# A change to a kernel

A Trainium2 kernel in raw Bass. Each change is traced through the code before it is run; then its result is given, and at the end why.

## The inputs

From the reference program:

~~~python
kernel_name = 'mk_vit_tower_cls_d1_tok_img1024_r4_c0a0ec'
~~~

The reference program's inputs, by name, type and shape:

~~~text
x: float32 [128, 3, 64, 64]
cls_tok: float32 [1, 1, 256]
L0_tok_W: float32 [256, 768]
L0_tok_b: float32 [256]
L0_tok_pos_emb: float32 [16, 256]
L0_attn_wq: float32 [256, 256]
L0_attn_wk_a: float32 [64, 256]
L0_attn_wk_b: float32 [256, 64]
L0_attn_wv_a: float32 [64, 256]
L0_attn_wv_b: float32 [256, 64]
L0_attn_wo: float32 [256, 256]
L0_ffn_Wq: float32 [256, 1024]
L0_ffn_bq: float32 [1024]
L0_ffn_Wk: float32 [256, 1024]
L0_ffn_bk: float32 [1024]
L0_ffn_Wv: float32 [256, 1024]
L0_ffn_bv: float32 [1024]
L0_ffn_Wr: float32 [256, 16]
L0_ffn_br: float32 [16]
L0_ffn_Wo: float32 [256, 256]
L0_ffn_bo: float32 [256]
~~~

## The kernel

This version passes the check below. Parts that the changes do not touch are left out, as marked.

~~~python
from contextlib import ExitStack
import concourse.bass as bass
from concourse import mybir
ALU = mybir.AluOpType
ACT = mybir.ActivationFunctionType
AX_X = mybir.AxisListType.X
F32 = mybir.dt.float32
F16 = mybir.dt.float16
I32 = mybir.dt.int32
P = 128
B = 128
D = 256
KT = D // P
NPATCH = 16
NTOK = NPATCH + 1
# ... lines 16 to 19 left out
NSLOT = 4
EPS = 1e-5
BANK = 512
QROW = 32
IPG = P // QROW
NGRP = B // IPG
CHUNKS = [[0]] + [[4 * c + 1 + i for i in range(4)] for c in range(NPATCH // 4)]
UG = 2
UI = UG * IPG
# ... lines 29 to 31 left out
TP = IPG
NTILE = (B * NSLOT + NE * (TP - 1)) // TP
GR = 7
GU = 2 * GR
PU = GU * TP
NV = NTILE // GU
NPAIR = NTILE * TP
assert NV * GU == NTILE
TCOL = TP * NTOK
# ... lines 41 to 47 left out
XS, WS = 16.0, 64.0
# ... lines 49 to 52 left out
for _name, _n in (("ident", P), ("own_head", HH), ("even", 1), ("odd", 1), ("eps", 1), ("eps_scaled", 1), ("cos", D), ("sin", D),
                  ("before", P), ("one", P), ("tri", NE * NE), ("tile_starts", B // TP), ("pair", NPAIR),
                  ("row", 1), ("slot", NSLOT * NE), ("br", NE)):
# ... lines 56 to 60 left out
def free(ap, *dims):
    return bass.AP(ap.tensor, ap.offset, [tuple(ap.ap[0])] + [tuple(d) for d in dims])
def flat(ap):
    return ap.rearrange("p a b -> p (a b)")
def build(nc, a, out, pair_rows):
    with ExitStack() as ctx:
        wsplit = nc.dram_tensor("wsplit", (NE, P, WHEAD), F16, kind="Internal").ap()
        def sb(name, cols, dt=F32):
            return ctx.enter_context(nc.sbuf_tensor(name, [P, cols], dt))
        def sem(name):
            return ctx.enter_context(nc.semaphore(name))
# ... lines 72 to 79 left out
        _bd_words = GU * TCOL
        bd_odd = r1[:, _bd:_bd + _bd_words].bitcast(F16).rearrange("p (x g n) -> p x g n", x=2, g=GU)
        _xg = KT * 2 * PU * QROW
# ... lines 83 to 86 left out
        og = r1[:, _og:_og + NSLOT * NTOK * HD2].rearrange("p (s n) -> p s n", s=NSLOT)
# ... lines 88 to 111 left out
        k2 = r3[:, _k2:_k2 + GU * TCOL].bitcast(F16).rearrange("p (u n) -> p u n", u=2)
        _k2l = _k2 + GU * TCOL
        k2l = r3[:, _k2l:_k2l + GU * TCOL].bitcast(F16).rearrange("p (u n) -> p u n", u=2)
        k2l32 = r3[:, _k2l:_k2l + GU * TCOL]
        _pT = _k2l + GU * TCOL
        p2Tx = r3[:, _pT:_pT + 2 * GU * QROW].bitcast(F16).rearrange("p (u x g q) -> p u x g q", u=2, x=2, g=GU)
# ... lines 118 to 125 left out
        bvT = sb("bvT", KT * NSLOT * NE)[:, :].rearrange("p (k e) -> p k e", k=KT)
        pick_row = sb("pick_row", NE)
        quad = sb("quad", IPG)
# ... lines 129 to 137 left out
        pairs_of = sb("pairs_of", NPAIR, F16)
# ... lines 139 to 154 left out
        mv = sb("mv", 2 * NTOK * 2)[:, :].rearrange("p (n s) -> p n s", s=2)
        sd = sb("sd", 2 * NTOK)
        rstd = sb("rstd", 2 * NTOK)
        shift = sb("shift", NTOK)
        xs = sb("xs", 2 * D)[:, :].rearrange("p (u d) -> p u d", u=2)
        mx = sb("mx", 2 * 32)[:, :].rearrange("p (u b) -> p u b", u=2)
        rs = sb("rs", 2 * 32)[:, :].rearrange("p (u b) -> p u b", u=2)
        rinv = sb("rinv", 2 * 32)[:, :].rearrange("p (u b) -> p u b", u=2)
        odd_part = sb("odd_part", 2 * 136)[:, :].rearrange("p (f n) -> p f n", f=2)
        msumT = sb("msumT", KT * P)[:, :].rearrange("p (k n) -> p k n", k=KT)
# ... lines 165 to 170 stand in the diff
            return ps[:, i * BANK + lo:i * BANK + hi]
        def const(name):
            lo, hi = CONSTS[name]
            return cst[:, lo:hi]
        ident = const("ident")
        ld = {n: sem(f"ld_{n}") for n in
              ("tokw", "x0_0", "x0_1", "x0_2", "x0_3", "x1", "x2", "x3", "cst", "cst_rest", "cls", "pos0", "pos1", "tokb", "wq", "wlat", "wk",
               "late", "w0", "w1", "w2", "w3", "b", "bv")}
        head_in = [sem(f"head_in{s}") for s in range(6)]
        w_stored = sem("w_stored")
# ... lines 181 to 195 left out
        bd_ready = sem("bd_ready")
        bd_last = sem("bd_last")
# ... lines 198 to 246 left out
        msum_done = sem("msum_done")
        msum_ready = sem("msum_ready")
        logits_done = sem("logits_done")
        nmax_ready = sem("nmax_ready")
        rexp_done = sem("rexp_done")
        route = sem("route")
        mask_ready = sem("mask_ready")
        ranks_done = sem("ranks_done")
        compared = sem("compared")
        head_col = sem("head_col")
        head_row = sem("head_row")
# ... lines 258 to 263 stand in the diff
        fill_act = sem("fill_act")
        fill_dve = sem("fill_dve")
        qk_done = sem("qk_done")
        q2_ready = sem("q2_ready")
        q2_low = sem("q2_low")
        k2_ready = sem("k2_ready")
        k2_low = sem("k2_low")
        k2_twice = sem("k2_twice")
        v2_low = sem("v2_low")
        pT_high = sem("pT_high")
        pT_low = sem("pT_low")
# ... lines 275 to 282 left out
        pv2_done = sem("pv2_done")
        o2_ready = sem("o2_ready")
        o2_stored = [sem(f"o2_stored{i}") for i in range(2)]
        og_ready = [sem(f"og_ready{s}") for s in range(NSLOT)]
        og2_dve = sem("og2_dve")
        og2_act = sem("og2_act")
        og_turned = sem("og_turned")
        ogT_high = sem("ogT_high")
        ogT_ready = sem("ogT_ready")
        wo2_high = sem("wo2_high")
        wo2_split = sem("wo2_split")
# ... lines 294 to 299 stand in the diff
        HALF_PROJ = NPROJ // 2
        SPREAD = TCOL // 16 * 16
        def rows_of(v, first, rows, lo=0, n=GU):
            return bass.AP(pair_rows.tensor, (v * PU + IPG * lo) * PITCH + first * HD2,
                           [(HD2, rows), (IPG * PITCH, n), (1, HD2)])
        def stores(i):
            return 32 * (len(range(i, NV, 2)) + (i == (NV - 1) % 2))
        LATE = 5 * 16
        FIRST_PART = 3
        ACT_STORES = 4
        def slot_of(t):
# ... lines 311 to 319 left out
        def bd_of(v):
            return bd_odd if v % 2 else bd_even
        def xg_of(v):
            return (xg_odd if v // 2 % 2 else xg_even)[:, :, PU * QROW * (v % 2):]
        def fill_bank(at):
            return at % 4 if at < NFILL else at % 2
        def turn_bank(k, i):
            return i % 2 if k else i
        def turned_heads(k, i, x):
            lo, n = P * BATCHES[i][0], P * len(BATCHES[i])
            return ogT1[:, i % 2, x, 0:n] if k else ogT0[:, x, lo:lo + n]
# ... lines 331 to 336 stand in the diff
        FILLS = []
        for u in range(0, NV, 2):
            FILLS += [(u, 2, (k,), first, 4) for k in range(2 * KT) for first in range(0, NTOK - 1, 4)]
            FILLS += [(u, 2, tuple(range(2 * KT)), NTOK - 1, 1)]
        ON_ACT = [at % 3 != 1 for at in range(NFILL)]
        IN_SLOT = {}
        for v in range(NV - 2):
            for f, on_act in enumerate(SLOT_ON_ACT):
                IN_SLOT[v, f] = [len(ON_ACT)]
                ON_ACT.append(on_act)
                if f == EXTRA and v % 2 == 0:
# ... lines 348 to 356 left out
        def fill_ends(at):
            u, units, ks, first, n = FILLS[at]
            if len(ks) > 1:
                return (free(xg_of(u)[:, 0, first:], (2 * PU * QROW, len(ks)), (QROW, PU * units)),
                        free(bank(fill_bank(at)), (PU * units, len(ks)), (1, PU * units)))
            return (free(xg_of(u)[:, ks[0], first:], (QROW, PU * units), (1, n)),
                    free(bank(fill_bank(at)), (1, PU * units), (PU * units, n)))
        block = ctx.enter_context(nc.Block())
        @block.sync
        def _(sp):
# ... lines 367 to 397 left out
            for s in range(NSLOT):
# ... lines 399 to 417 left out
            def weights_of(words, g):
                head = (words[g // PACKED] >> (HEAD_BITS * (g % PACKED))) % NE
                return split_rows[bass.ds(head * (P * WHEAD), P * WHEAD)].rearrange("(p n) -> p n", p=P)
# ... lines 421 to 426 left out
            def store_rows(v):
                sp.wait_ge(o2_ready, 2 * (v + 1))
                sp.dma_start(rows_of(v, 0, SPREAD), o2[0:SPREAD, v % 2]).then_inc(o2_stored[v % 2], 16)
                sp.dma_start(rows_of(v, SPREAD, TCOL - SPREAD), o2[SPREAD:TCOL, v % 2]).then_inc(o2_stored[v % 2], 16)
# ... lines 431 to 438 left out
            for lo in (0, GR):
                sp.wait_ge(o2_ready, 2 * (NV - 1) + lo // GR + 1)
                sp.dma_start(rows_of(NV - 1, 0, SPREAD, lo, GR), o2[0:SPREAD, (NV - 1) % 2, lo:lo + GR])\
                    .then_inc(o2_stored[(NV - 1) % 2], 16)
# ... lines 443 to 448 left out
        def _(pool):
# ... lines 450 to 458 left out
            def bias(n):
                pool.tensor_tensor(h[:, n, :], h[:, n, :], tokb[:, :], ALU.add).then_inc(hb_ready, 1)
            def rotate(w, i):
                pool.tensor_tensor(w[:, 0, :], w[:, 0, :], const("cos"), ALU.mult).then_inc(turning, 1)
                pool.tensor_tensor(w[:, 1, :], w[:, 1, :], const("sin"), ALU.mult).then_inc(turning, 1)
                pool.wait_ge(turning, 2 * i + 2)
                pool.tensor_tensor(w[:, 0, :], w[:, 0, :], w[:, 1, :], ALU.add).then_inc(rotated, 1)
# ... lines 466 to 477 left out
            def expand(u):
                if u >= 2:
                    pool.wait_ge(s_done, u - 1)
                pool.tensor_tensor(
                    free(kx[:, u % 2, 0, :], (ROWH, UI), (NTOK, HH), (1, NTOK)),
                    free(kr[:, 0, UI * NTOK * u:], (NTOK, UI), (0, HH), (1, NTOK)),
                    free(const("own_head"), (0, UI), (1, HH), (0, NTOK)), ALU.mult).then_inc(kx0_ready, 1)
            def normalise(u):
                pool.wait_ge(rinv_ready, u + 1)
                pool.tensor_tensor(p1[:, u % 2, :, 0:NTOK], p1[:, u % 2, :, 0:NTOK],
                                   free(rinv[:, u % 2, :], (1, 32), (0, NTOK)), ALU.mult).then_inc(norm_done, 1)
# ... lines 489 to 504 left out
            def clear_gaps(u):
                pool.memset(free(xg_even[:, 0, PU * QROW * u + NTOK:], (2 * PU * QROW, 2 * KT), (QROW, PU), (1, 1)),
                            0.0).then_inc(xg_clear, 1)
                pool.memset(free(xg_even32[:, PU * QROW // 2 * u + NTOK // 2 + 1:], (PU * QROW, 2 * KT), (QROW // 2, PU),
                                 (1, QROW // 2 - NTOK // 2 - 1)), 0.0).then_inc(xg_clear, 1)
            def clear_odd_gaps(k):
                pool.memset(free(xg_odd[:, k, NTOK:], (QROW, 4 * PU), (1, 1)), 0.0).then_inc(xg_clear, 1)
                pool.memset(free(xg_odd32[:, PU * QROW * k + NTOK // 2 + 1:], (QROW // 2, 4 * PU),
                                 (1, QROW // 2 - NTOK // 2 - 1)), 0.0).then_inc(xg_clear, 1)
            gaps = (QROW, 2 * GU * IPG), (1, QROW - NTOK)
# ... lines 515 to 521 left out
            def add_bias(n):
                pool.tensor_tensor(h[:, n, :], h[:, n, :], bo[:, :], ALU.add).then_inc(hbo_ready, 1)
            def biased(v):
                return min(NTOK, max(0, 2 * (v - 1)))
            def keys_twice(v, r):
# ... lines 527 to 534 left out
                elif (v, r) == (NV - 1, 1):
                    pool.wait_ge(pT_high, NV - 1)
                elif r == 1:
                    pool.wait_ge(bd_ready, 4 * (v - 1) + 1)
                elif biased(v):
                    pool.wait_ge(hbo_ready, biased(v))
                else:
                    pool.wait_ge(bd_ready, 4 * (v - 1))
                lo, n = GR * TCOL * r, GR * TCOL
                pool.tensor_copy(k2[0:HD2, v % 2, lo:lo + n], k2[HD2:P, v % 2, lo:lo + n]).then_inc(k2_twice, 1)
            def split_high(v):
                pool.wait_ge(k2_twice, min(2 * v + 3, 2 * NV))
                pool.wait_ge(p2T_ready, v + 1)
                if v >= 2:
                    pool.wait_ge(bd_ready, 4 * (v - 1))
                pool.tensor_copy(free(p2Tx[:, v % 2, 0], (QROW, GU), (1, NTOK)),
                                 free(p2T[:, v % 2], (QROW, GU), (1, NTOK))).then_inc(pT_high, 1)
            def split_low(v):
                if v == NV - 2:
                    pool.wait_ge(k2_twice, 2 * NV)
                pool.wait_ge(pT_high, v + 1)
                pool.tensor_tensor(free(p2Tx[:, v % 2, 1], (QROW, GU), (1, NTOK)),
                                   free(p2T[:, v % 2], (QROW, GU), (1, NTOK)),
                                   free(p2Tx[:, v % 2, 0], (QROW, GU), (1, NTOK)), ALU.subtract).then_inc(pT_low, 1)
            def block_diagonal(v, r, x):
                pool.wait_ge(pT_low if x else pT_high, v + 1)
                if v >= 2:
                    pool.wait_ge(pv2_done, 2 * (v - 2) + r + 1)
# ... lines 563 to 568 stand in the diff
                if v >= 1:
# ... lines 570 to 575 stand in the diff
                    clear_odd_gaps(KT)
                if v >= 1:
                    pool.wait_ge(k2_twice, 2 * v + 2)
                    block_diagonal(v - 1, 0, 1)
                    block_diagonal(v - 1, 1, 0)
                    block_diagonal(v - 1, 1, 1)
                if v == 1:
                    pool.wait_ge(bo_ready, 1)
                for n in range(biased(v), biased(v + 1)):
                    add_bias(n)
                keys_twice(v + 1, 0)
            split_high(NV - 2)
            keys_twice(NV - 1, 1)
            split_low(NV - 2)
# ... lines 590 to 608 stand in the diff
                i = (turned_pairs(c - 1) if c else 0) + k
                act.wait_ge(xn_turned, i + 1)
                if c >= 2:
                    act.wait_ge(proj_in, 4 * (c - 2) + 2)
                    act.wait_ge(lat_in, c - 1)
                n = min(2, len(CHUNKS[c]) - 2 * k) * P
                nc.scalar.activation(free(xnT[:, c % 2, 0, 2 * P * k:], (512, KT), (1, n)),
                                     free(bank(2 + k), (256, KT), (1, n)), ACT.Copy).then_inc(xnT_ready, 1)
            def project_out(r):
                act.wait_ge(proj_in, r + 1)
                chunk = CHUNKS[r // 4]
                nc.scalar.activation(free((qr if r % 4 < 2 else kr)[:, r % 2, chunk[0]:], (1, len(chunk)), (NTOK, B)),
                                     free(bank(4 + r % 4), (P, len(chunk)), (1, P)), ACT.Copy).then_inc(proj_act, 1)
# ... lines 622 to 626 left out
            def latents_out(c):
                chunk = CHUNKS[c]
                act.wait_ge(lat_in, c + 1)
                for g in range(UG):
                    nc.scalar.activation(
                        free(lat[:, chunk[0] + P * g:], (1, len(chunk)), (QROW * UI, NU), (QROW, IPG)),
                        free(bank(2, g), (P, len(chunk)), (UI, NU), (UG, IPG)), ACT.Copy).then_inc(lat_ready, 1)
            def split_high(s):
                act.wait_ge(ld[f"w{s}"], 16)
                nc.scalar.activation(wring[:, NE // 2 * (s % 2):NE // 2 * (s % 2 + 1), s // 2, 0, :],
                                     wst[:, s, :].rearrange("p (e d) -> p e d", e=NE // 2), ACT.Copy, scale=WS)\
# ... lines 638 to 661 left out
            nc.scalar.activation(wb[:, :], braw[:, 0:P], ACT.Copy, scale=WS).then_inc(b_high, 1)
            project_out(4 * (len(CHUNKS) - 1) + 2)
            def v1_out(r):
                act.wait_ge(v_in, r + 1)
                nc.scalar.activation(free(v1[:, 2 * r, :], (1, BANK)), bank(4 + r % 4), ACT.Copy).then_inc(v_act, 1)
            def expand(u):
                if u >= 2:
                    act.wait_ge(s_done, u - 1)
                for e in range(HH):
                    lo = CONSTS["own_head"][0] + e
                    nc.scalar.activation(free(kx[:, u % 2, 1, e * NTOK:], (ROWH, UI), (1, NTOK)),
                                         free(kr[:, 1, UI * NTOK * u:], (NTOK, UI), (1, NTOK)), ACT.Copy,
                                         scale=cst[:, lo:lo + 1]).then_inc(kx1_ready, 1)
# ... lines 675 to 685 left out
            def odd_heads(u):
                act.wait_ge(pv_done, IPG * (u + 1))
                if u >= 1:
                    act.wait_ge(oT_ready, 2 * u)
                nc.scalar.activation(free(odd_part[:, 0, :], (136, 2), (NTOK, UI), (1, NTOK)),
                                     free(bank(4 + 2 * (u % 2), NTOK), (2 * NTOK, 2), (P, UI), (1, NTOK)),
                                     ACT.Copy, scale=const("odd")).then_inc(odd_ready, 1)
            for i in range(NU + 3):
                if i < NU:
                    act.wait_ge(sub_done, i + 1)
                    nc.scalar.activation(p1[:, i % 2, :, 0:NTOK], p1[:, i % 2, :, 0:NTOK], ACT.Exp,
                                         scale=HD1 ** -0.5).then_inc(exp_done, 1)
# ... lines 698 to 704 left out
            nc.scalar.activation(ident16[:, :], ident, ACT.Copy).then_inc(small, 1)
            for i in range(NTOK + 2):
                if i >= 2:
# ... lines 708 to 711 left out
                    nc.scalar.activation(xs[:, n % 2, :], h[:, n, :], ACT.Identity, bias=shift[:, n:n + 1],
                                         scale=rstd[:, NTOK + n:NTOK + n + 1]).then_inc(xs_ready, 1)
                if i < NTOK:
                    at = NTOK + i
                    act.wait_ge(mv2_ready, i + 1)
                    nc.scalar.activation(sd[:, at:at + 1], mv[:, at, 1:2], ACT.Sqrt, bias=const("eps_scaled"),
                                         scale=XS ** -2).then_inc(sd2_ready, 1)
                if i >= 2:
                    act.wait_ge(xs_ready, n + 1)
                    nc.scalar.activation(xh[:, n, :], xs[:, n % 2, :], ACT.Copy).then_inc(xh_ready, 1)
# ... lines 722 to 726 left out
            nc.scalar.activation(bv_out, bank(5, 0, D)[0:HD2], ACT.Copy).then_inc(bv_out_ready, 1)
            act.wait_ge(wo1_done, NTOK)
            def fill_out(at):
# ... lines 730 to 735 left out
                nc.scalar.activation(dst, src, ACT.Copy).then_inc(fill_act, 1)
# ... lines 737 to 741 left out
            def q_out(v, r):
# ... lines 743 to 748 left out
                nc.scalar.activation(free(q2[0:HD2, v % 2, GR * r, :], (P, GR), (QROW, IPG), (1, NTOK)),
                                     free(bank(2 + r)[0:HD2], (TCOL, GR), (NTOK, IPG), (1, NTOK)), ACT.Copy,
                                     scale=1 / (XS * WS)).then_inc(q2_ready, 1)
            def k_high(v, r):
# ... lines 753 to 756 left out
                lo, n = GR * TCOL * r, GR * TCOL
                nc.scalar.activation(k2[HD2:P, v % 2, lo:lo + n], bank(2 + r, 0, n)[HD2:P], ACT.Copy,
                                     scale=1 / (XS * WS)).then_inc(k2_ready, 1)
            def v_out(v, r):
                act.wait_ge(v2_in, 2 * v + r + 1)
                if v >= 2:
                    act.wait_ge(pv2_done, 2 * (v - 2) + r + 1)
                    act.wait_ge(v2_low, 2 * (v - 2) + r + 1)
                nc.scalar.activation(v2[:, v % 2, 0, GR * r:GR * r + GR, 0:HD2], free(bank(4), (HD2, GR), (1, HD2)), ACT.Copy,
                                     scale=1 / (XS * WS)).then_inc(v2_ready, 1)
            def pick(v):
# ... lines 768 to 770 left out
                for j in range(IPG):
                    rows = slice(QROW * j, QROW * j + QROW)
                    nc.scalar.activation(free(p2[rows, v % 2, 0, :], (GR * QROW, 2), (QROW, GR), (1, NTOK)),
                                         free(bank(5, NTOK * j)[rows], (BANK, 2), (TCOL, GR), (1, NTOK)),
                                         ACT.Copy).then_inc(picked, 1)
            def store_rows(v):
                act.wait_ge(o2_ready, 2 * (v + 1))
                act.dma_start(rows_of(v, 0, SPREAD), o2[0:SPREAD, v % 2]).then_inc(o2_stored[v % 2], 16)
                act.dma_start(rows_of(v, SPREAD, TCOL - SPREAD), o2[SPREAD:TCOL, v % 2]).then_inc(o2_stored[v % 2], 16)
            def exponent(v):
                act.wait_ge(sub2_done, v + 1)
                nc.scalar.activation(p2[:, v % 2, :, 0:NTOK], p2[:, v % 2, :, 0:NTOK], ACT.Exp,
                                     scale=HD2 ** -0.5).then_inc(exp2_done, 1)
# ... lines 784 to 786 left out
            for v in range(NV - 1):
# ... lines 788 to 797 left out
                if v == 0:
                    act.wait_ge(slots_turned, 1)
                    nc.scalar.activation(slotsT, bank(7, 0, P)[0:HD2], ACT.Copy).then_inc(slotsT_ready, 1)
                v_out(v, 0)
                fills_out(v, 3, 4, 5)
                q_out(v, 1)
                k_high(v, 1)
                fills_out(v, 6)
                fills_out(v, 7)
                v_out(v, 1)
            pick(NV - 2)
            k_high(NV - 1, 0)
            exponent(NV - 2)
            q_out(NV - 1, 0)
            k_high(NV - 1, 1)
            q_out(NV - 1, 1)
            v_out(NV - 1, 0)
            pick(NV - 1)
            exponent(NV - 1)
            v_out(NV - 1, 1)
            for x in range(2):
                act.wait_ge(pT_low if x else pT_high, NV)
                if x == 0:
                    act.wait_ge(pv2_done, 2 * (NV - 2))
                for i in range(IPG):
                    nc.scalar.activation(free(bd_of(NV - 1)[:, x, GR, NTOK * i:], (TCOL, GR), (1, NTOK)),
                                         free(p2Tx[:, (NV - 1) % 2, x, GR], (QROW, GR), (1, NTOK)), ACT.Copy,
                                         scale=quad[:, i:i + 1]).then_inc(bd_last, 1)
            act.wait_ge(ld["late"], LATE)
            nc.scalar.activation(free(wo2x[:, 0, 0, :], (1, KT * D)), free(wo2[:, 0, :], (1, KT * D)), ACT.Copy,
                                 scale=WS).then_inc(wo2_high, 1)
            for lo in (0, GR):
                act.wait_ge(o2_ready, 2 * (NV - 1) + lo // GR + 1)
                act.dma_start(rows_of(NV - 1, SPREAD, TCOL - SPREAD, lo, GR),
# ... lines 832 to 838 stand in the diff
                        .then_inc(og2_act, 1)
                for i, batch in enumerate(BATCHES):
                    e = len(BATCHES) * k + i
                    act.wait_ge(og_turned, e + 1)
                    if k == 1 and i >= 2:
                        act.wait_ge(wo2_done, BATCHES[i - 2][-1] + 1)
                    n = P * len(batch)
                    nc.scalar.activation(turned_heads(k, i, 0), bank(turn_bank(k, i), 0, n), ACT.Copy, scale=XS)\
                        .then_inc(ogT_high, 1)
        @block.vector
        def _(dve):
            dve.memset(ps[:, 0:4 * BANK], 0.0).then_inc(ps_clear, 1)
            def norm_stats(n):
                if n:
                    dve.wait_ge(embedded, n)
                    dve.wait_ge(hb_ready, n)
                    dve.tensor_tensor(h[:, n, :], bank((n - 1) % 2, 0, D), h[:, n, :], ALU.add).then_inc(h_ready, 1)
# ... lines 856 to 859 left out
            def norm_out(n):
# ... lines 861 to 866 left out
                dve.tensor_scalar(xn[:, n % 8, :], h[:, n, :], mv[:, n, 0:1], rstd[:, n:n + 1],
                                  ALU.subtract, ALU.mult).then_inc(xn_ready, 1)
# ... lines 869 to 880 left out
            def split_low(s):
                dve.wait_ge(w_high, s + 1)
                own = slice(NE // 2 * (s % 2), NE // 2 * (s % 2 + 1))
                dve.scalar_tensor_tensor(out=wring[:, own, s // 2, 1, :],
                                         in0=wst[:, s, :].rearrange("p (e d) -> p e d", e=NE // 2), scalar=WS,
                                         in1=wring[:, own, s // 2, 0, :], op0=ALU.mult, op1=ALU.subtract)\
# ... lines 887 to 912 left out
            dve.scalar_tensor_tensor(out=wb[low_rows, :], in0=braw[low_rows, 0:P], scalar=WS, in1=wb[low_rows, :],
                                     op0=ALU.mult, op1=ALU.subtract).then_inc(b_split, 1)
# ... lines 915 to 932 left out
            for i in range(NU + 3):
                if 2 <= i < NU + 2:
                    u = i - 2
                    dve.wait_ge(norm_done, u + 1)
                    if u >= 2:
                        dve.wait_ge(pv_done, IPG * (u - 1))
# ... lines 939 to 945 left out
                if 1 <= i < NU + 1:
                    u = i - 1
                    dve.wait_ge(exp_done, u + 1)
                    dve.tensor_reduce(rs[:, u % 2, :], p1[:, u % 2, :, 0:NTOK], AX_X, ALU.add).then_inc(rs_ready, 1)
# ... lines 950 to 957 left out
                if i >= 3:
                    u = i - 3
                    dve.wait_ge(odd_ready, u + 1)
                    for f in range(2):
                        dve.scalar_tensor_tensor(
# ... lines 963 to 966 left out
                            op0=ALU.mult, op1=ALU.add).then_inc(oT_ready, 1)
            dve.wait_ge(ld["cst_rest"], 16)
            dve.tensor_tensor(pick_row[:, :], ident[:, 0:NE], ident[:, QROW:QROW + NE], ALU.add).then_inc(made, 1)
            dve.tensor_reduce(quad[:, :], ident.rearrange("p (j n) -> p j n", j=IPG), AX_X, ALU.add).then_inc(made, 1)
            dve.scalar_tensor_tensor(out=head_part[:, :], in0=ident[:, 0:NE], scalar=1 / XS,
                                     in1=const("pair")[:, 0:NE], op0=ALU.mult, op1=ALU.mult).then_inc(made, 1)
            def residual(n):
                dve.wait_ge(wo1_done, n + 1)
                dve.tensor_tensor(h[:, n, :], bank(n % 4, 0, D), h[:, n, :], ALU.add).then_inc(h2_ready, 1)
# ... lines 976 to 981 left out
            def scale(n):
                dve.wait_ge(sd2_ready, n + 1)
                dve.reciprocal(rstd[:, NTOK + n:NTOK + n + 1], sd[:, NTOK + n:NTOK + n + 1]).then_inc(rstd2_ready, 1)
            def shift_of(n):
                dve.wait_ge(rstd2_ready, n + 1)
                dve.scalar_tensor_tensor(out=shift[:, n:n + 1], in0=mv[:, NTOK + n, 0:1], scalar=-1.0,
                                         in1=rstd[:, NTOK + n:NTOK + n + 1], op0=ALU.mult, op1=ALU.mult)\
                    .then_inc(shift_ready, 1)
            for n in range(NTOK + 2):
                if n < NTOK:
                    residual(n)
                if n >= 2:
                    scale(n - 2)
# ... lines 995 to 1001 left out
            dve.tensor_reduce(sd[:, 0:1], head_part[:, :], AX_X, ALU.add).then_inc(made, 1)
            dve.wait_ge(made, 4)
            dve.wait_ge(bits_placed, PACKED + 2)
            dve.tensor_scalar(head16[:, :], bit_place[:, :], sd[:, 0:1], None, ALU.mult).then_inc(made, 1)
# ... lines 1006 to 1013 left out
            over, inv, overs, at_slot = rt[:, 176:192], rt[:, 192:193], rt[:, 193:194], rt[:, 196:200]
# ... lines 1015 to 1017 left out
            hot = rt[:, 832:832 + NPAIR]
            placed = rt[:, 832 + NPAIR:832 + NPAIR + NSLOT * NE]
# ... lines 1020 to 1023 left out
            step(dve.scalar_tensor_tensor(out=logits, in0=bank(6, 0, NE), scalar=1 / (NTOK * XS),
                                          in1=const("br"), op0=ALU.mult, op1=ALU.add))
# ... lines 1026 to 1028 left out
            step(dve.tensor_scalar(dist, ex, inv, None, ALU.mult))
            step(dve.max(top[:, :], dist))
            fourth = top[:, NSLOT - 1:NSLOT]
# ... lines 1032 to 1034 left out
            step(dve.tensor_reduce(overs, over, AX_X, ALU.add))
            dve.wait_ge(compared, 2)
            step(dve.tensor_tensor_scan(taken, zeros[:, :], level, overs, ALU.add, ALU.add))
            step(dve.scalar_tensor_tensor(out=taken, in0=taken, scalar=float(NSLOT), in1=level,
                                          op0=ALU.is_le, op1=ALU.mult))
            dve.tensor_tensor(chosen, over, taken, ALU.add).then_inc(mask_ready, 1)
            dve.wait_ge(mask_ready, 1)
            step(dve.tensor_tensor_scan(taken, zeros[:, :], chosen, 0.0, ALU.add, ALU.add))
            step(dve.tensor_tensor(slot, taken, chosen, ALU.subtract))
            dve.wait_ge(ranks_done, 1)
            step(dve.tensor_scalar(count, bank(7, 0, NE), (TP - 1) / 2, QUADS, ALU.add, ALU.add))
            step(dve.tensor_tensor_scan(end, minus_quads[:, :], count, 0.0, ALU.add, ALU.add))
            step(dve.scalar_tensor_tensor(out=base, in0=end, scalar=QUADS, in1=count, op0=ALU.add, op1=ALU.subtract))
            both = ((NE, 2), (1, NE))
            step(dve.tensor_tensor(free(sq1, *both), free(base, *both), free(pick_row[:, :], (0, 2), (1, NE)), ALU.mult))
            step(dve.tensor_reduce(span, free(sq1, *both), AX_X, ALU.add))
            tile_pair = free(const("pair"), (TP, NTILE))
            step(dve.tensor_scalar(sq2[:, 0:NTILE], tile_pair, span[:, 0:1], XS, ALU.is_ge, ALU.mult))
            dve.scalar_tensor_tensor(out=tile_head[:, :], in0=tile_pair, scalar=span[:, 1:2],
                                     in1=sq2[:, 0:NTILE], op0=ALU.is_lt, op1=ALU.mult).then_inc(head_col, 1)
            dve.wait_ge(ranks_done, 2)
            step(dve.tensor_tensor(place, base, in_head, ALU.add))
            step(dve.tensor_tensor(place, place, chosen, ALU.mult))
            dve.wait_ge(head_row, 1)
            dve.tensor_copy(heads[0:1, :], bank(7, 64, 64 + WORDS * NV)[0:1]).then_inc(heads_ready, 1)
            by_slot = ((NE, NSLOT), (1, NE))
            step(dve.tensor_tensor(free(sl, *by_slot), free(slot, (0, NSLOT), (1, NE)),
                                   free(const("slot"), *by_slot), ALU.is_equal))
            step(dve.tensor_tensor(free(placed, *by_slot), free(sl, *by_slot), free(place, (0, NSLOT), (1, NE)),
                                   ALU.mult))
            step(dve.tensor_reduce(at_slot, free(placed, *by_slot), AX_X, ALU.add))
            dve.tensor_copy(idx[:, :], at_slot).then_inc(idx_ready, 1)
            def one_hot(lo, hi):
                for s in range(NSLOT):
                    if s == 0:
                        step(dve.tensor_scalar(hot[:, lo:hi], const("pair")[:, lo:hi], at_slot[:, 0:1], None,
                                               ALU.is_equal))
                    else:
                        last = s == NSLOT - 1
                        ins = dve.scalar_tensor_tensor(
                            out=pairs_of[:, lo:hi] if last else hot[:, lo:hi], in0=const("pair")[:, lo:hi],
                            scalar=at_slot[:, s:s + 1], in1=hot[:, lo:hi], op0=ALU.is_equal, op1=ALU.add)
                        if last:
# ... lines 1078 to 1080 left out
            one_hot(0, 2 * PU)
# ... lines 1082 to 1094 left out
            def q_low(v, r):
# ... lines 1096 to 1100 left out
                rows = ((P, GR), (QROW, IPG), (1, NTOK))
                dve.scalar_tensor_tensor(
                    out=free(q2[HD2:P, v % 2, GR * r, :], *rows),
                    in0=free(bank(2 + r)[0:HD2], (TCOL, GR), (NTOK, IPG), (1, NTOK)), scalar=1 / (XS * WS),
                    in1=free(q2[0:HD2, v % 2, GR * r, :], *rows), op0=ALU.mult, op1=ALU.subtract).then_inc(q2_low, 1)
            def k_low(v, r):
# ... lines 1107 to 1111 left out
                lo, n = GR * TCOL * r, GR * TCOL
                dve.scalar_tensor_tensor(
                    out=k2l[0:HD2, v % 2, lo:lo + n], in0=bank(2 + r, 0, n)[HD2:P], scalar=1 / (XS * WS),
                    in1=k2[HD2:P, v % 2, lo:lo + n], op0=ALU.mult, op1=ALU.subtract).then_inc(k2_low, 1)
            def v_low(v, r):
                dve.wait_ge(v2_ready, 2 * v + r + 1)
                if v >= 2:
                    dve.wait_ge(pv2_done, 2 * (v - 2) + r + 1)
                dve.scalar_tensor_tensor(
                    out=v2[:, v % 2, 1, GR * r:GR * r + GR, 0:HD2], in0=free(bank(4), (HD2, GR), (1, HD2)),
                    scalar=1 / (XS * WS), in1=v2[:, v % 2, 0, GR * r:GR * r + GR, 0:HD2],
                    op0=ALU.mult, op1=ALU.subtract).then_inc(v2_low, 1)
            def soft_in(v):
                dve.wait_ge(picked, IPG * (v + 1))
# ... lines 1126 to 1129 left out
            def turn(v):
# ... lines 1131 to 1133 left out
                if v >= 2:
                    dve.wait_ge(pT_low, v - 1)
                dve.transpose(free(p2T[:, v % 2], (1, GU * QROW)), free(p2[:, v % 2], (1, GU * QROW)))\
                    .then_inc(p2T_ready, 1)
            def head_out(v, r):
                at = 2 * v + r
                dve.wait_ge(pv2_done, at + 1)
                if v >= 2:
                    dve.wait_ge(o2_stored[v % 2], v // 2 * 32)
                dve.reciprocal(rinv[0:TCOL, r, 0:GR], free(bank(weigh_bank(v, r), HD2)[0:TCOL], (VCOL, GR)))\
                    .then_inc(rinv2_ready, 1)
                dve.wait_ge(rinv2_ready, at + 1)
                dve.tensor_tensor(o2[0:TCOL, v % 2, GR * r:GR * r + GR, :],
                                  free(bank(weigh_bank(v, r))[0:TCOL], (VCOL, GR), (1, HD2)),
                                  free(rinv[0:TCOL, r, :], (1, GR), (0, HD2)), ALU.mult).then_inc(o2_ready, 1)
            for at in range(NFILL):
                if not ON_ACT[at]:
                    fill_out(at)
# ... lines 1152 to 1161 stand in the diff
                k_low(v, 0)
                if v >= 1:
                    turn(v - 1)
                if v == 1:
                    dve.wait_ge(bv_done, 1)
                    dve.wait_ge(ld["late"], LATE)
                    dve.tensor_tensor(bo[:, :], bank(7, 0, D), bo[:, :], ALU.add).then_inc(bo_ready, 1)
                fills_out(v, 4, 5)
                v_low(v, 0)
                q_low(v, 0)
                q_low(v, 1)
# ... lines 1173 to 1178 left out
            soft_in(NV - 2)
            k_low(NV - 1, 0)
            turn(NV - 2)
            q_low(NV - 1, 0)
            k_low(NV - 1, 1)
            q_low(NV - 1, 1)
            head_out(NV - 3, 0)
            v_low(NV - 1, 0)
            head_out(NV - 3, 1)
            soft_in(NV - 1)
            turn(NV - 1)
            head_out(NV - 2, 0)
            v_low(NV - 1, 1)
            head_out(NV - 2, 1)
            head_out(NV - 1, 0)
            head_out(NV - 1, 1)
            dve.wait_ge(wo2_high, 1)
            dve.scalar_tensor_tensor(out=free(wo2x[:, 1, 0, :], (1, KT * D)), in0=free(wo2[:, 0, :], (1, KT * D)),
# ... lines 1197 to 1203 stand in the diff
            def low_heads(k, i):
                e = len(BATCHES) * k + i
                dve.wait_ge(ogT_high, e + 1)
                dve.scalar_tensor_tensor(out=turned_heads(k, i, 1), in0=bank(turn_bank(k, i), 0, P * len(BATCHES[i])),
                                         scalar=XS, in1=turned_heads(k, i, 0), op0=ALU.mult, op1=ALU.subtract)\
                    .then_inc(ogT_ready, 1)
            lay_out(0)
            low_heads(0, 0)
            low_heads(0, 1)
            lay_out(2)
# ... lines 1214 to 1216 left out
            for i, batch in enumerate(BATCHES):
                if i + 1 < len(BATCHES):
                    low_heads(1, i + 1)
                for n in batch:
                    dve.wait_ge(wo2_done, n + 1)
                    dve.wait_ge(hbo_ready, n + 1)
                    dve.scalar_tensor_tensor(out=h[:, n, :], in0=bank(2 + n % WO_BANKS, 0, D), scalar=1 / (XS * WS),
                                             in1=h[:, n, :], op0=ALU.mult, op1=ALU.add).then_inc(y_ready, 1)
        @block.tensor
        def _(pe):
# ... lines 1227 to 1274 left out
            def keep_awake(times):
                for i in range(times):
                    pe.matmul(bank(3), ident16[:, :], free(ident16[:, :], (0, 4), (1, P)), start=True, stop=True)
# ... lines 1278 to 1295 left out
            def scores(u):
# ... lines 1297 to 1300 left out
                for f in range(2):
                    for i in range(UI):
                        j, at = QROW * (i % IPG), i // IPG * ROWH
                        img = UI * u + UG * (i % IPG) + i // IPG
# ... lines 1305 to 1308 left out
            def weigh(u):
# ... lines 1310 to 1312 left out
                for turn, j in enumerate((0, 2, 1, 3)):
                    rows = slice(QROW * j, QROW * j + NTOK)
                    if turn >= 2:
                        pe.wait_ge(pv_done, IPG * u + turn - 1)
                    for g in range(UG):
                        for f in range(2):
                            at = 2 * P * (j % 2) + P * g + 2 * NTOK * f
                            for c in range(4):
                                b = 16 * f + HH * g + 2 * c
                                lo = P * f + QROW * c
                                mm = pe.matmul(bank(4 + 2 * (u % 2) + j // 2, at, at + 2 * NTOK)[QROW * c:QROW * c + QROW],
                                               v1[rows, UG * u + g, lo:lo + QROW],
                                               p1T[rows, u % 2, b:b + 2, 0:NTOK], start=True, stop=True)
# ... lines 1326 to 1383 left out
            keep_awake(0)
# ... lines 1385 to 1391 left out
            def gather_fill(at):
# ... lines 1393 to 1401 left out
                cols = PU * units
                for i, (k, n) in enumerate((k, first + n) for k in ks for n in range(tokens)):
                    x = (xh, xl)[k // KT]
                    lo = P * (k % KT)
                    mm = pe.matmul(bank(fill_bank(at), cols * i, cols * i + cols), x[:, n, lo:lo + P],
                                   pairs_of[:, PU * u:PU * u + cols], start=True, stop=True)
# ... lines 1408 to 1415 left out
            def qk(v, r):
# ... lines 1417 to 1420 left out
                pe.matmul(bank(2 + r, 0, GR * TCOL), wb[:, :], free(tile_head[:, GR * at:], (1, GR), (0, TCOL)),
                          start=True, stop=False)
                for i in range(GR):
# ... lines 1424 to 1426 left out
                    dst = bank(2 + r, TCOL * i, TCOL * i + TCOL)
# ... lines 1428 to 1446 left out
            def scores2(v, r):
# ... lines 1448 to 1450 left out
                if v == 0:
                    pe.wait_ge(gap_clear, 2)
                if v >= 1:
                    pe.wait_ge(picked, IPG * v)
                for i in range(GR):
                    g = GR * r + i
                    dst = bank(5 + r, TCOL * i, TCOL * i + TCOL)
                    pe.matmul(dst, q2[:, v % 2, g, :], k2[:, v % 2, TCOL * g:TCOL * g + TCOL], start=True, stop=False)
                    mm = pe.matmul(dst, q2[:, v % 2, g, :], k2l[:, v % 2, TCOL * g:TCOL * g + TCOL],
                                   start=False, stop=True)
                mm.then_inc(s2_done, 1)
            def weigh2(v, r):
                last = (v, r) == (NV - 1, 1)
                if last:
                    pe.wait_ge(bd_last, 2 * IPG)
                else:
                    pe.wait_ge(bd_ready, 4 * v + 2 * r + 2)
                if v < 2:
                    pe.wait_ge(ones_set, 2)
                pe.wait_ge(v2_low, 2 * v + r + 1)
                if 2 * v + r >= 1 and not last:
                    pe.wait_ge(o2_ready, 2 * v + r)
                for i in range(GR):
                    g = GR * r + i
                    for m, (b, x) in enumerate(((0, 0), (0, 1), (1, 0))):
                        mm = pe.matmul(bank(weigh_bank(v, r), VCOL * i, VCOL * i + HD2 + 1)[0:TCOL], bd_of(v)[:, b, g, :],
                                       v2[:, v % 2, x, g, 0:HD2 + 1], start=m == 0, stop=m == 2)
                mm.then_inc(pv2_done, 1)
            keep_awake(0)
            pe.wait_ge(b_split, 1)
# ... lines 1481 to 1523 left out
            keep_awake(9)
            weigh2(NV - 1, 0)
            weigh2(NV - 1, 1)
            pe.wait_ge(ld["late"], LATE)
            def turn_heads(k, i):
                e = len(BATCHES) * k + i
                pe.wait_ge(og2_dve, 2 * (k + 1) - (i == 0))
                pe.wait_ge(og2_act, 2 * (k + 1) - (i == 0))
                if k == 1:
                    pe.wait_ge(ogT_ready, i + 1 if i < 2 else e - 1)
                for at, n in enumerate(BATCHES[i]):
                    mm = pe.transpose(bank(turn_bank(k, i), P * at, P * at + P), og2[:, n, P * k:P * k + P], ident)
# ... lines 1536 to 1542 stand in the diff
            turn_heads(1, 0)
            for i, batch in enumerate(BATCHES):
                if i + 1 < len(BATCHES):
                    turn_heads(1, i + 1)
                pe.wait_ge(ogT_ready, len(BATCHES) + i + 1)
                for at, n in enumerate(batch):
                    if n >= WO_BANKS:
                        pe.wait_ge(y_ready, n - WO_BANKS + 1)
                    terms = [(k, x, w) for k in range(KT) for x, w in ((0, 0), (0, 1), (1, 0))]
                    for m, (k, x, w) in enumerate(terms):
                        mm = pe.matmul(bank(2 + n % WO_BANKS, 0, D), turned_heads(k, i, x)[:, P * at:P * at + P],
                                       wo2x[:, w, k, :], start=m == 0, stop=m == len(terms) - 1)
                    mm.then_inc(wo2_done, 1)
def constants(np, br):
# ... lines 1557 to 1566 left out
    put("pair", np.arange(NPAIR)[None, :])
# ... lines 1568 to 1576 left out
    put("slot", np.repeat(np.arange(NSLOT), NE)[None, :])
# ... lines 1578 to 1581 left out
def kernel(**inputs):
# ... lines 1583 to 1589 left out
    rows = np.concatenate([np.arange(D), np.arange(D) ^ 1])
    image = i["x"].reshape(B, 3, 4, 16, 4, 16).transpose(2, 1, 3, 5, 4, 0).reshape(4, PKT, P, 512)
    wk = np.zeros((P, 2 * D), np.float32)
    wk[:64] = i["L0_attn_wk_b"][rows].T
# ... lines 1594 to 1596 left out
    w = np.concatenate(heads, axis=3)
    w = w.reshape(KT, P, 2, NE // 2 * 192).transpose(0, 2, 1, 3).reshape(4, P, NE // 2 * 192)
    bias = np.concatenate([i[f"L0_ffn_b{n}"].reshape(NE, HD2) for n in "qkv"], axis=1)
    wb = np.zeros((2, P, NE // 2 * 192), np.float32)
    wb[:, 0] = wb[:, QROW] = bias.reshape(2, NE // 2 * 192)
    arrays = {
# ... lines 1603 to 1608 left out
        "wq": tiled(i["L0_attn_wq"][rows].T).reshape(P, KT, 2, D),
# ... lines 1610 to 1622 left out
    pair_rows = nc.dram_tensor("pair_rows", (NPAIR, NTOK * HD2), F32, kind="Internal").ap()
    build(nc, aps, out, pair_rows)
    r = run_bass_kernel_spmd(nc, [{f"in_{n}": v for n, v in arrays.items()}], core_ids=[0])
    return r.results[0]["out"]
~~~

## The check

Each version is built for the chip and then run in the instruction-level simulator with its race detector on. The run must end, and the outputs must be finite and agree with the reference within bounds. A version can fail by a data race, a semaphore race, a deadlock, NaN or inf, wrong values, a read of memory that it has not written, or a refusal by the build. The simulator fills memory that was never written with NaN and refuses most reads of bytes that still belong to an earlier tile.

## Change 1, to the kernel above

~~~diff
--- before.py
+++ after.py
@@ -165,6 +165,8 @@
         rt = r2[:, 2048:3584]
         warm = sb("warm", 1)
         idx = sb("idx", NSLOT, I32)
+        idx_late = sb("idx_late", NSLOT, I32)
+        aside = sb("aside", NSLOT)
         heads = sb("heads", WORDS * NV, I32)
         ps = ctx.enter_context(nc.psum_tensor("ps", [P, 8 * BANK], F32))
         def bank(i, lo=0, hi=BANK):
@@ -258,6 +260,8 @@
         heads_ready = sem("heads_ready")
         pairs_ready = sem("pairs_ready")
         idx_ready = sem("idx_ready")
+        issued = sem("issued")
+        set_aside = sem("set_aside")
         hbo_ready = sem("hbo_ready")
         xg_clear = sem("xg_clear")
         fill_done = sem("fill_done")
@@ -294,6 +298,8 @@
         wo2_done = sem("wo2_done")
         y_ready = sem("y_ready")
         stored = sem("stored")
+        def gathered_rows(s):
+            return 32 if s in EARLY else 16
         def turned_pairs(c):
             return sum(-(-len(x) // 2) for x in CHUNKS[:c + 1])
         NPROJ = 4 * len(CHUNKS)
@@ -331,6 +337,9 @@
         BATCHES = [list(range(n, min(n + 4, NTOK))) for n in range(0, NTOK, 4)]
         WO_BANKS = 6
         OG_FIRST = 4
+        EARLY = {0: NV - 5, 2: NV - 5, 1: NV - 3}
+        LATE_ORDER = (0, 1, 3, 2)
+        NOWHERE = 4096
         NFILL = 17
         SLOT_ON_ACT = (True, False, True, False, True, False, True, True)
         EXTRA = 1
@@ -563,6 +572,14 @@
                 pool.tensor_tensor(free(bd_of(v)[:, x, GR * r, :], (TCOL, GR), (NTOK, IPG), (1, NTOK)),
                                    free(p2Tx[:, v % 2, x, GR * r], (QROW, GR), (0, IPG), (1, NTOK)),
                                    free(quad[:, :], (0, GR), (1, IPG), (0, NTOK)), ALU.mult).then_inc(bd_ready, 1)
+            def gather_early(s):
+                for i in range(2):
+                    pool.wait_ge(o2_stored[i], 32 * len(range(i, EARLY[s], 2)))
+                pool.wait_ge(idx_ready, 2)
+                rows = PU * EARLY[s]
+                pool.indirect_dma_start(og[:, s, :], None, pair_rows[0:rows],
+                                        bass.IndirectOffsetOnAxis(ap=idx[:, s:s + 1], axis=0),
+                                        bounds_check=rows - 1, oob_is_err=False, engine_sem=issued)                    .then_inc(og_ready[s], 16)
             pool.wait_ge(made, 2)
             keys_twice(0, 0)
             for v in range(NV - 1):
@@ -570,6 +587,10 @@
                     split_high(v - 1)
                     split_low(v - 1)
                     block_diagonal(v - 1, 0, 0)
+                if v == NV - 2:
+                    gather_early(0)
+                    gather_early(2)
+                    pool.wait_ge(issued, 2)
                 keys_twice(v, 1)
                 if v == 0:
                     clear_odd_gaps(0)
@@ -590,19 +611,26 @@
             for r in range(2):
                 for x in range(2):
                     block_diagonal(NV - 2, r, x)
+            gather_early(1)
             split_high(NV - 1)
             split_low(NV - 1)
             for x in range(2):
                 block_diagonal(NV - 1, 0, x)
             for n in range(biased(NV - 1), NTOK):
                 add_bias(n)
+            for s in EARLY:
+                pool.wait_ge(og_ready[s], 16)
             for i in range(2):
                 pool.wait_ge(o2_stored[i], stores(i))
-            pool.wait_ge(idx_ready, 1)
-            for s in range(NSLOT):
-                pool.indirect_dma_start(og[:, s, :], None, pair_rows,
-                                        bass.IndirectOffsetOnAxis(ap=idx[:, s:s + 1], axis=0))\
-                    .then_inc(og_ready[s], 16)
+            for s in LATE_ORDER:
+                if s in EARLY:
+                    pool.indirect_dma_start(og[:, s, :], None, pair_rows,
+                                            bass.IndirectOffsetOnAxis(ap=idx_late[:, s:s + 1], axis=0),
+                                            bounds_check=NPAIR - 1, oob_is_err=False).then_inc(og_ready[s], 16)
+                else:
+                    pool.indirect_dma_start(og[:, s, :], None, pair_rows,
+                                            bass.IndirectOffsetOnAxis(ap=idx[:, s:s + 1], axis=0))\
+                        .then_inc(og_ready[s], 16)
         @block.scalar
         def _(act):
             def turned(c, k):
@@ -832,7 +860,7 @@
                               o2[SPREAD:TCOL, (NV - 1) % 2, lo:lo + GR]).then_inc(o2_stored[(NV - 1) % 2], 16)
             for k in range(KT):
                 s = 2 * k + 1
-                act.wait_ge(og_ready[s], 16)
+                act.wait_ge(og_ready[s], gathered_rows(s))
                 for lo, hi in ((0, OG_FIRST), (OG_FIRST, NTOK)):
                     nc.scalar.activation(free(og2[:, lo, HD2 * s:], (D, hi - lo), (1, HD2)),
                                          free(og[:, s, HD2 * lo:], (HD2, hi - lo), (1, HD2)), ACT.Copy)\
@@ -1152,10 +1180,18 @@
             dve.tensor_tensor(free(sl, *by_slot), free(sl, *by_slot), free(chosen, (0, NSLOT), (1, NE)),
                               ALU.mult).then_inc(slots_ready, 1)
             one_hot(2 * PU, 4 * PU)
+            def late_rows():
+                for s in EARLY:
+                    dve.tensor_scalar(aside[:, s:s + 1], at_slot[:, s:s + 1], float(PU * EARLY[s]), float(NOWHERE),
+                                      ALU.is_lt, ALU.mult).then_inc(set_aside, 1)
+                dve.wait_ge(set_aside, len(EARLY))
+                dve.tensor_tensor(idx_late[:, 0:len(EARLY)], at_slot[:, 0:len(EARLY)], aside[:, 0:len(EARLY)], ALU.add)\
+                    .then_inc(idx_ready, 1)
             for v in range(NV - 1):
                 fills_out(v, 0, 1)
                 if v == 0:
                     one_hot(4 * PU, NPAIR)
+                    late_rows()
                 if v >= 1:
                     soft_in(v - 1)
                 fills_out(v, 2, 3)
@@ -1197,7 +1233,7 @@
                                      scalar=WS, in1=free(wo2x[:, 0, 0, :], (1, KT * D)), op0=ALU.mult,
                                      op1=ALU.subtract).then_inc(wo2_split, 1)
             def lay_out(s):
-                dve.wait_ge(og_ready[s], 16)
+                dve.wait_ge(og_ready[s], gathered_rows(s))
                 for lo, hi in ((0, OG_FIRST), (OG_FIRST, NTOK)):
                     dve.tensor_copy(free(og2[:, lo, HD2 * s:], (D, hi - lo), (1, HD2)),
                                     free(og[:, s, HD2 * lo:], (HD2, hi - lo), (1, HD2))).then_inc(og2_dve, 1)
@@ -1536,7 +1572,7 @@
                 mm.then_inc(og_turned, 1)
             for i in range(2):
                 pe.wait_ge(o2_stored[i], stores(i))
-            keep_awake(24)
+            keep_awake(12)
             pe.wait_ge(wo2_split, 1)
             for i in range(len(BATCHES)):
                 turn_heads(0, i)
~~~

### Trace

1. Hunks in order.
- `idx_late` (I32, 4 columns) and `aside` (F32, 4 columns) are new SBUF.
- `issued` and `set_aside` are new semaphores.
- `gathered_rows(s)` gives 32 for s in `EARLY`, else 16.
- `EARLY`, `LATE_ORDER` and `NOWHERE` are new constants.
- Pool gains `gather_early(s)`: waits on `o2_stored` and `idx_ready`, then an indirect DMA into `og[:, s]`.
- Pool calls it for 0 and 2 at v == NV-2, then waits `issued` 2.
- Pool calls it for 1 after the block diagonals of NV-2. The final gathers change order, and three of them use `idx_late`.
- ACT waits `gathered_rows(s)` on `og_ready`.
- DVE adds `late_rows()` at v == 0, and `lay_out` waits `gathered_rows(s)`.
- PE runs `keep_awake(12)` in place of 24.

2. Sizes. With NE = 16 (`L0_ffn_Wr` is [256, 16]): NTILE = (512 + 48)/4 = 140, GU = 14, NV = 10, and 10*14 = 140 meets the assert. PU = 56 and NPAIR = 560. `EARLY` is {0: 5, 2: 5, 1: 7}, so rows are 280, 280 and 392. The new tensors add 32 bytes a partition, which is small. Two semaphores are added; the declaration list is partly left out, but the Trainium skill's overview gives the 256 on the core, of which some are reserved, and some two dozen loads plus about a hundred declared lines likely leave room.

3. Index arithmetic. `aside[:, s]` is (at_slot < 280 or 392) * 4096. An index of 279 is in bounds early (`bounds_check` 279) and becomes 4375 late, above 559, so it is skipped. An index of 280 is skipped early and stays 280 late, so it is gathered. For s = 1 the split is 391/392. Each row is fetched exactly once. All values are below 2^24, so fp32 is exact. No og row used later stays unwritten. Slot 3 uses `idx` and all of `pair_rows`, as before.

4. Order inside `late_rows`. Three `tensor_scalar` operations write columns 0, 2 and 1 of `aside`, each incrementing `set_aside`. `dve.wait_ge(set_aside, 3)` precedes the add, which covers the same-engine hazard. The add reads columns 0:3, all written, and writes `idx_late[:, 0:3]`; the pool reads columns 0, 1 and 2 only. Both inputs are fp32 SBUF on DVE, and the integer output converts as the existing `tensor_copy(idx...)` from fp32 does.

5. Is `at_slot` still alive in `late_rows`? It sits at r2 column 2048 + 196 = 2244. `one_hot(4 * PU, NPAIR)` reads it just before. That call's last operation may announce `pairs_of`, after which another engine could reuse r2. The tenants of r2 and the increment after `if last:` are left out. Nothing printed shows an overwrite, so this stays an open risk, not a fault.

6. `idx_ready`. The copy to `idx` brings 1, `late_rows` brings 2, both on DVE. `pool.wait_ge(idx_ready, 2)` needs both increments, so either index tensor is complete. The removed `wait_ge(idx_ready, 1)` at the end is subsumed by the earlier stronger waits on the same queue.

7. Are units 0..4 in DRAM before gathers 0 and 2? For i = 0 the wait is 32*len{0,2,4} = 96; for i = 1 it is 32*len{1,3} = 64. Could unit 6's increments make up 96 while unit 4 is still landing? `head_out(6)` waits `o2_stored[0]` at 6//2*32 = 96 before writing o2, and stores of 6 wait `o2_ready` 14. So no increment of unit 6 exists before unit 4 has landed. For i = 1, unit 5 waits 64 the same way. Slot 1 waits 128 (0,2,4,6) and 96 (1,3,5); units 8 and 7 are held behind 128 and 96. Each threshold can be met by one set only.

8. DRAM overlap. Later stores run while the early gathers read. Unit 5 starts at pair 5*56 = 280 and the gather view is `pair_rows[0:280]`. Unit 7 starts at 392 and the view is `[0:392]`. The ranges are disjoint, provided PITCH is NTOK*HD2, which its declared row length suggests. The bound in the instruction matches the view.

9. SBUF overlap. og lies in r1, as `bd_odd` does; `_og` is left out. Formerly og was written after everything, and now at v = 8. If it shares xg_odd (units 6 and 7), are their readers finished? Before gathering, the pool passed `split_high(7)`, waiting `p2T_ready` 8. That transpose follows `soft_in(7)`, which waits `picked` 32. ACT issues `pick(7)` after `v_out(7, 1)`: the tail shows `pick(NV - 2)` after the loop, so `pick(v-1)` belongs to iteration v. `v_out(7, 1)` waits `v2_in` 16, the last projection of unit 7, so the reads of xg_odd are ordered ahead of the gather. An overlap with xg_even, which units 8 and 9 read, or with `bd_odd` would race, but no printed line gives that overlap.

10. Deadlock at v = 8. The pool needs unit 4 stored. DVE's tail starts with `head_out(NV - 3)`, so units 0..6 are handled in loop iterations up to 8, and unit 4 at about 6. `weigh2(4, r)` needs `bd_ready` up to 20, which the pool gave in its own iteration 5. The pool has therefore supplied everything already. For slot 1, the preceding `block_diagonal(8, 1, x)` waits `pv2_done` 2*6+2 = 14, so unit 6 is weighed. Its `head_out` needs only o2 slots and that result, and its stores are on SP or ACT. The order of those stores is partly left out, but ACT's printed tail waits for `pT_low` 10 after every loop store.

11. `issued` 2. Gathers 0 and 2 each carry `engine_sem=issued`, before the wait. One increment per gather reaches 2; gather 1 brings it to 3 with no later wait. The wait sits ahead of `keys_twice(8, 1)` and depends on nothing after it.

12. Second gathers. `for s in EARLY: pool.wait_ge(og_ready[s], 16)` comes before any late gather. The Trainium skill's DMA page says that only the full 16 means the data has landed and that two DMAs in flight on one semaphore can fill each other's count; here the first is complete before the second is issued. Hence both writes to `og[:, s]` are ordered, and 32 can be met by both only. ACT waits 32 for slot 1 and 16 for 3; DVE waits 32 for 0 and 2. `stores(1)` is 5*32+32 = 192 and `stores(0)` is 160, both before the late gathers. If a skipped index still completes its DMA, the count reaches 16; `oob_is_err=False` asks for that.

13. Order 0, 1, 3, 2: DVE lays out 0 then 2, ACT lays out 1 then 3. Each has its own semaphore, and Pool waits for nothing between the late gathers, so no circular wait arises.

14. PE `keep_awake(12)` writes bank 3 fewer times with start and stop set. `turn_heads(0, 3)` writes bank 3 later on the same queue, in order. The waits around it are unchanged.

15. Weighing. No printed line gives a failure. The riskiest new access is the early write of `og` while the pipeline still runs; its odd-buffer readers are closed by `act.wait_ge(v2_in, 2 * v + r + 1)` ahead of `pick(7)`. DRAM reads are ordered by Pool's own waits on `o2_stored`, whose thresholds `dve.wait_ge(o2_stored[v % 2], v // 2 * 32)` makes unambiguous. The remaining doubt is the unseen layout of r1 and r2, where a data race would be the likeliest fault. The forecast is that the version passes.

Verdict before the run: it passes the check (chance of passing: 74 in 100).

### Result

The version failed with a data race.

~~~text
RaceCondition: Serialization hazard (Pool instruction with Q7 core 4 reading SBUF partitions 64-79 then Pool instruction with Q7 core 0 reading SBUF partitions 64-79): the earlier instruction completes at semaphore $239 >= 16 and engine Pool has only waited for $239 >= 0 when the current instruction issues; two Q7 cores both reading, or both writing, the same 16 SBUF partitions at the same time can corrupt data and hang the Pool engine (seen on trn2 hardware). Make the Pool engine wait for the earlier instruction's completion before it issues the current one.
Earlier instruction:
I-1787 :  PL DMACopy out=[dt.float32@r1_set+5304:[[12544, 128], [1, 1088]]] in=[dt.float32@pair_rows_set:[[1088, 280], [1, 1088]], dt.int32@idx_set:[[4, 128], [1, 1]], R[Pool_val_279_1785]] queue=qPoolDynamic mode=Copy oob_is_err=False cce_op=AluOpType.bypass single_packet=False ant_dge_precooked=False  update:S[og_ready0]+=16 update:S[issued]++1
Current instruction:
I-1798 :  PL TensorCopy wait:S[bd_ready]>=29 out=[dt.float16@r3_set+18396:[[25600, 64], [1, 476]]] in=[dt.float16@r3_set+1656796:[[25600, 64], [1, 476]]]  update:S[k2_twice]++1
~~~

## Trying a fix

The earlier instruction is `gather_early(0)`: its bound register is 279 and it updates `og_ready0`. The current one waits `bd_ready` 29 = 4*7+1, so it is `keys_twice(8, 1)`. The gather reads `idx` from partition 0, so core 4 takes partitions 64-79; the copy reads `k2[HD2:P]` from partition 64, so core 0 takes them. The added `pool.wait_ge(issued, 2)` stands between them, but the message takes completion as `og_ready0` (semaphore 239) at 16, of which Pool has waited for 0. Trace step 11 only counted `issued`. Both gathers must complete before `keys_twice(NV - 1 - 1, 1)`, so the repair waits `og_ready[0]` and `og_ready[2]` at 16 there, keeping them early. Gather 1 needs none: every later Pool compute operand printed starts at partition 0.

~~~diff
--- before.py
+++ after.py
@@ -592,4 +592,6 @@
                     gather_early(2)
                     pool.wait_ge(issued, 2)
+                    for s in (0, 2):
+                        pool.wait_ge(og_ready[s], 16)
                 keys_twice(v, 1)
                 if v == 0:
~~~

The two waits put the full completion of both gathers ahead of `keys_twice(8, 1)` and of both copies of unit 9. The opposite order is already covered, by `k2_twice` 17 in `split_high(7)` and 20 in `split_low(8)`. The gathers depend only on stores already awaited, so no cycle arises, and the later threshold of 32 is unchanged. The main risk left is a fault hidden behind this one: `og` sharing `r1` with a buffer still in use, whose layout is mostly left out. Chance of passing: 77 in 100.

The patched version passed the check.

The run confirms that waiting `og_ready[0]` and `og_ready[2]` at 16 clears the reported pairing and that no second fault shows in the check; the patched version was not run on a chip. The patch cures the fault that the message reports, giving up Pool's overlap with gathers 0 and 2. Issuing them beside `gather_early(1)` would also avoid the pairing, but later. The gathers do not "depend only on stores": they also wait `idx_ready` 2.

## Why change 1 failed

The deciding rule comes from the message: where different Q7 cores of two Pool instructions both read, or both write, the same 16 SBUF partitions, Pool has to have waited for the earlier one's completion, here `og_ready[s]` at 16, before it issues the later one. Before the change all gathers followed the last half-shifted copy, and `split_low(NV - 2)` had waited `k2_twice` 2*NV.

The two-core hazard is real on trn2; the printed code leaves open whether `issued` rises after all cores have finished reading, so chip harm is unclear (not run).

The trace in hindsight. Step 11 stopped short, though what it states holds. It counted `issued` to 2 and said the wait "sits ahead of `keys_twice(8, 1)` and depends on nothing after it". That tests only for deadlock. It took the wait for sufficient without asking whether `engine_sem=issued` marks completion.

No step examined the operands of the next Pool instruction, `pool.tensor_copy(k2[0:HD2, v % 2, lo:lo + n], k2[HD2:P, v % 2, lo:lo + n])`. The same test applied to `keys_twice(v + 1, 0)` and `keys_twice(NV - 1, 1)`, both also issued in the failing version before `og_ready` is awaited; in the patched version the new waits precede them too. The Trainium skill's GPSIMD page warns that consecutive Pool instructions are no barrier between cores, which should have prompted it.

The recounts in steps 2, 3, 7 and 12 hold. Step 15 is false where it says "No printed line gives a failure": the printed `gather_early` and `keys_twice` give this pairing, and its likeliest fault, the layout of r1 and r2, was not what the message reports. Step 10 is wrong in one detail that does not bear on the fault: DVE's tail starts with `soft_in(NV - 2)`, and `head_out(NV - 3, 0)` is only the first `head_out` there.

To carry over. When a Pool instruction moves on its queue, count the cores of its operands and of its neighbours' operands from each operand's start partition. Where different cores both read, or both write, the same 16 partitions, a wait by Pool for the earlier instruction's completion or an explicit drain must come before Pool issues the later one, whichever of the two comes first; for the indirect DMAs here that wait is for the full 16 on the completion semaphore. Here the indices start at partition 0, so the operands to look for are those that start at another partition.
